# A change to a kernel

A Trainium2 kernel in raw Bass for eight cores. Each change is traced through the code before it is run; then its result is given, and at the end why.

## The inputs

From the reference program:

~~~python
kernel_name = 'mk_prb_d1_jaxref_1024_2ffdf8'
def setup_inputs(seed: int = 0):
    np.random.seed(seed)
    _w = jnp.asarray
    def _L0_attn_setup():
        import jax, jax.numpy as jnp
        import numpy as np
        D_MODEL = 1024
        D_STATE = 128
        D_CONV = 4
        EXPAND = 2
        HEADDIM = 64
        D_INNER = EXPAND * D_MODEL
        NHEADS = D_INNER // HEADDIM
        CONV_DIM = D_INNER + 2 * D_STATE
        D_IN_PROJ = 2 * D_INNER + 2 * D_STATE + NHEADS
        EPS = 1e-05
        B, L = (2, 4096)
        key = jax.random.key(seed)
        ks = jax.random.split(key, 8)
        return {'x': jax.random.normal(ks[0], (B, L, D_MODEL), dtype=jnp.float32), 'in_proj_w': jax.random.normal(ks[1], (D_MODEL, D_IN_PROJ), dtype=jnp.float32) * 0.02, 'conv_w': jax.random.normal(ks[2], (D_CONV, CONV_DIM), dtype=jnp.float32) * 0.2, 'conv_b': jnp.zeros((CONV_DIM,), dtype=jnp.float32), 'norm_w': jnp.ones((D_INNER,), dtype=jnp.float32), 'out_proj_w': jax.random.normal(ks[3], (D_INNER, D_MODEL), dtype=jnp.float32) * 0.02, 'dt_bias': jax.random.normal(ks[4], (NHEADS,), dtype=jnp.float32) * 0.1, 'A_log': jax.random.normal(ks[5], (NHEADS,), dtype=jnp.float32) * 0.1, 'D': jnp.ones((NHEADS,), dtype=jnp.float32)}
    _L0_attn_in = _L0_attn_setup()
    def _L0_ffn_setup():
        import jax, jax.numpy as jnp
        import numpy as np
        NUM_EXPERTS = 8
        TOP_K = 2
        N_EMBD = 1024
        B, T = (4, 2048)
        key = jax.random.key(seed)
        k_x, k_g, k_e = jax.random.split(key, 3)
        x = jax.random.normal(k_x, (B, T, N_EMBD), dtype=jnp.float32)
        scale = 1.0 / np.sqrt(N_EMBD)
        gate_w = jax.random.uniform(k_g, (NUM_EXPERTS, N_EMBD), dtype=jnp.float32, minval=-scale, maxval=scale)
        expert_w = jax.random.uniform(k_e, (NUM_EXPERTS, N_EMBD, N_EMBD), dtype=jnp.float32, minval=-scale, maxval=scale)
        return {'x': x, 'gate_w': gate_w, 'expert_w': expert_w}
    _L0_ffn_in = _L0_ffn_setup()
    _d = {
        "L0_attn_x": _L0_attn_in["x"],
        "L0_attn_in_proj_w": _L0_attn_in["in_proj_w"],
        "L0_attn_conv_w": _L0_attn_in["conv_w"],
        "L0_attn_conv_b": _L0_attn_in["conv_b"],
        "L0_attn_norm_w": _L0_attn_in["norm_w"],
        "L0_attn_out_proj_w": _L0_attn_in["out_proj_w"],
        "L0_attn_dt_bias": _L0_attn_in["dt_bias"],
        "L0_attn_A_log": _L0_attn_in["A_log"],
        "L0_attn_D": _L0_attn_in["D"],
        "L0_ffn_gate_w": _L0_ffn_in["gate_w"],
        "L0_ffn_expert_w": _L0_ffn_in["expert_w"],
    }
    _x0 = _d["L0_attn_x"]
    _d["L0_attn_x"] = jax.random.normal(jax.random.fold_in(jax.random.key(seed), 1), (8, 2048, 1024), dtype=_x0.dtype)
    del _x0
    return _d
~~~

## The kernel

This version passes the check below. Parts that the changes do not touch are left out, as marked.

~~~python
import numpy as np
import ml_dtypes
import concourse.bass as bass
import concourse.mybir as mybir
from concourse.bass_utils import run_bass_kernel_spmd
from contextlib import ExitStack
F32 = mybir.dt.float32
BF16 = mybir.dt.bfloat16
U32 = mybir.dt.uint32
I32 = mybir.dt.int32
BF = ml_dtypes.bfloat16
AF = mybir.ActivationFunctionType
ALU = mybir.AluOpType
AX = mybir.AxisListType
L = 2048
D = 1024
DI = 2048
NH = 32
HP = 64
NCH = 16
# ... lines 21 to 27 stand in the diff
C_CW = 0
# ... lines 29 to 34 left out
C_J128 = 210
# ... lines 36 to 51 stand in the diff
    return 8 + (n - 16) // 2, (n - 16) % 2
def z_after(n):
    return 2 * (n - 7) if n >= 8 else 0
class Ring:
# ... lines 56 to 58 left out
    def add(self, key):
        self.of[key] = self.n
        self.n += 1
def transpose_uses():
# ... lines 63 to 65 left out
    for n in range(NXU):
        if n < 8:
            r.add(("xn", 8 + n))
        if n == 11:
            r.add(("seg", 0))
# ... lines 71 to 78 stand in the diff
                   dynamic_dma_scratch_size=2048)
    d = {}
    def di(name, shape, dt):
        d[name] = nc.dram_tensor(name, shape, dt, kind="ExternalInput").ap()
    di("x", [L, D], F32)
    di("wx", [18, 128, NK * 128], F32)
    di("wz", [4, 128, NK * 512], F32)
    di("wdg", [128, NK * 40], F32)
    di("wo", [16, 128, D], F32)
    di("we", [NE, 128, NK * D], F32)
# ... lines 89 to 95 stand in the diff
    tp = transpose_uses()
    with ExitStack() as top:
        E = top.enter_context
        def sem(name):
            return E(nc.semaphore(name))
        cf_ld = sem("cf_ld")
        id_ld = sem("id_ld")
        cb_ld = sem("cb_ld")
# ... lines 104 to 111 left out
        xn_act = sem("xn_act")
        xn_pool = sem("xn_pool")
        xn_tr = sem("xn_tr")
# ... lines 115 to 117 left out
        xh_mm = sem("xh_mm")
# ... lines 119 to 123 left out
        sx_st = [sem("sx_st%d" % i) for i in range(3)]
# ... lines 125 to 131 stand in the diff
        dt_a = sem("dt_a")
# ... lines 133 to 140 left out
        rank_ev = sem("rank_ev")
# ... lines 142 to 150 stand in the diff
        ys_st = [sem("ys_st%d" % i) for i in range(3)]
# ... lines 152 to 178 left out
        def at(name, cols, dt, off):
            return nc.alloc_sbuf_tensor_at(name, [128, cols], dt, offset=off)
        o = base
        CF = at("CF", C_END, F32, o)
        o += C_END * 4 + 56
        o = (o + 63) // 64 * 64
        CB = at("CB", B_END, BF16, o)
# ... lines 186 to 198 left out
        PU1 = at("PU1", NCH, U32, o)
# ... lines 200 to 207 stand in the diff
        o += 64
# ... lines 209 to 228 left out
        BGO = o
# ... lines 230 to 232 left out
        ZST = [at("ZST%d" % i, 512, BF16, BGO + 6144 + i * 1024)
               for i in range(2)]
        o += L * 4
        XNO = o
        XN = at("XN", NK * L, BF16, XNO)
# ... lines 238 to 243 left out
        def room(k, e):
            return WEO + (k * NE + e) * D * 2
# ... lines 246 to 248 left out
        XNT = [at("XNT%d" % i, D, BF16, room(i % 8, 6 + i // 8))
# ... lines 250 to 255 left out
        LOG = at("LOG", 128, F32, r)
        EQ = at("EQ", 128, F32, r + 512)
        PRI = at("PRI", 128, F32, r + 1024)
        M1 = at("M1", 128, F32, r + 1536)
        r = room(5, 5)
        M2 = at("M2", 128, F32, r)
# ... lines 262 to 269 stand in the diff
        TOP2 = at("TOP2", NCH, F32, r + 1344)
        MXP = at("MXP", NCH, F32, r + 1408)
        DLT = at("DLT", NCH, F32, r + 1472)
        NCNT = at("NCNT", 8, F32, r + 1536)
# ... lines 274 to 283 stand in the diff
        p += 3 * 2048
        WZO = p
        WZ = [at("WZ%d" % i, NK * 512, BF16, p + i * 8192) for i in range(2)]
        p += 16384
        XB = [at("XB%d" % i, 1028, BF16, p + i * 2112) for i in range(2)]
# ... lines 289 to 308 stand in the diff
            size = cols * (4 if dt == F32 else 2)
# ... lines 310 to 334 left out
        PA = E(nc.psum_tensor([128, 2048], F32))
        PT = E(nc.psum_tensor([128, 1024], F32))
        PZ = E(nc.psum_tensor([128, 1024], F32))
        PTB = PT[:].bitcast(BF16)
        ident = CB[:, B_ID:B_ID + 128]
        def v3(ap, a):
            return ap.rearrange("p (a b) -> p a b", a=a)
        def mid(ap, n, m):
            return ap.to_broadcast([128, m, n]).transpose([0, 2, 1])
        def inner(ap, n, m):
            return ap.to_broadcast([128, n, m])
        def tpb(key, bf=False):
            b = tp.of[key] % 2
            if bf:
                return PTB[:, b * 1024:(b + 1) * 1024]
            return PT[:, b * 512:(b + 1) * 512]
        STORED = [n for n in range(NXU) if unit(n)[0] >= 2]
        sx_no = {n: i for i, n in enumerate(STORED)}
        def read_out(key):
            kind, i = key
            if kind == "xn":
                return xn_ev, i + 1
            if kind == "seg":
# ... lines 358 to 364 stand in the diff
            if n >= 2:
                event, count = read_out(tp_order[n - 2])
                e.wait_ge(event, count)
        def wt_of(ft):
# ... lines 369 to 371 left out
        def silu_out(n):
            ft, half = unit(n)
# ... lines 374 to 378 left out
        def prog_sync(e):
# ... lines 380 to 382 left out
            def store_x(n):
                m = sx_no[n]
                ft, half = unit(n)
                e.wait_ge(silu, n + 1)
                e.dma_start(out=sxd[(ft - 2) * 128:(ft - 1) * 128,
                                    half * D:(half + 1) * D],
                            in_=SXF[m % 3][:]).then_inc(sx_st[m % 3], 16)
            def store_z(u):
# ... lines 391 to 401 stand in the diff
            for c in range(1, 8):
                tokens(c)
            e.dma_start(out=CF[:], in_=d["cf"]).then_inc(cf_ld, 16)
            e.dma_start(out=CB[:, 128:], in_=d["cb"][:, 128:]
# ... lines 406 to 411 stand in the diff
                if 8 <= n < NXU:
                    store_z(z_after(n - 1))
                    store_z(z_after(n - 1) + 1)
            for u in range(z_after(NXU - 1), NZU):
                store_z(u)
            def out_weights(kt):
                if kt == 0:
                    e.wait_ge(z_mm, NZU)
                if kt >= 2:
# ... lines 421 to 436 stand in the diff
                e.dma_start(out=ysd[s * 128:(s + 1) * 128, :], in_=YST[b][:]
# ... lines 438 to 444 stand in the diff
                e.dma_start_transpose(
                    out=v3(SX[b][:], 1), in_=sxd[:, c * 128:(c + 1) * 128]
# ... lines 447 to 452 stand in the diff
            def chunk_res(c):
                b = c % 3
                if c >= 3:
# ... lines 456 to 482 stand in the diff
                    chunk_x(c + 3)
                    chunk_z(c + 3)
# ... lines 485 to 491 left out
        def prog_gpsimd(e):
            def proj_weights(ft):
                b, nth = wt_of(ft)
                if nth > 1:
                    e.wait_ge(xh_mm, 16 + 2 * (ft - 3 - 8) + 2)
                e.dma_start(out=WT[b][:], in_=d["wx"][ft]
                            ).then_inc(wt_ld[b], 16)
# ... lines 499 to 503 left out
            def expert(i):
                for k in range(NK):
                    e.dma_start(out=WE[k][:, i * D:(i + 1) * D],
                                in_=d["we"][i][:, k * D:(k + 1) * D]
                                ).then_inc(we_ld, 16)
            def rstd_of(c):
                e.wait_ge(ln_st, c + 1)
                e.tensor_scalar(RSTD[:, c:c + 1], MV[:, 2 * c + 1:2 * c + 2],
                                EPS, None, ALU.add).then_inc(rstd, 1)
# ... lines 513 to 516 left out
            def shift_of(c):
# ... lines 518 to 528 stand in the diff
            e.memset(HALO[:], 0.0).then_inc(zero, 1)
# ... lines 530 to 538 left out
            for c in range(8, NCH, 2):
# ... lines 540 to 542 left out
                e.tensor_scalar(XNT[c][:], XR[c][:], MV[:, 2 * c:2 * c + 1],
                                RSTD[:, c:c + 1], ALU.subtract, ALU.mult
                                ).then_inc(xn_pool, 1)
            z_weights(0)
            for ft in (8, 9, 10):
# ... lines 548 to 578 stand in the diff
                    for i in range(3):
# ... lines 580 to 582 left out
                e.indirect_dma_start(
                    out=Y1[b][:], out_offset=None, in_=ysd,
                    in_offset=bass.IndirectOffsetOnAxis(
                        ap=PU1[:, c:c + 1], axis=0)).then_inc(y1_ld[b], 16)
                e.indirect_dma_start(
                    out=Y2[b][:], out_offset=None, in_=ysd,
                    in_offset=bass.IndirectOffsetOnAxis(
                        ap=PU2[:, c:c + 1], axis=0)).then_inc(y2_ld[b], 16)
            e.wait_ge(e_mm, NSLOT)
            gather(0)
            gather(1)
            for c in range(NCH):
                e.wait_ge(ssq, c + 1)
                e.tensor_scalar(RMS[:, c:c + 1], SS[:, c:c + 1], EPS, None,
                                ALU.add).then_inc(ms_eps, 1)
# ... lines 598 to 602 left out
        def prog_tensor(e):
            def xn_transpose(c):
                if c < 8:
                    e.wait_ge(xn_act, c + 1)
                elif c % 2:
                    e.wait_ge(xn_act, 8 + (c - 7) // 2)
# ... lines 609 to 652 left out
            def z_proj(u):
# ... lines 654 to 665 left out
                li.then_inc(z_mm, 1)
            def segments():
                e.wait_ge(dt_a, 1)
                tp_wait(e, ("seg", 0))
                e.matmul(tpb(("seg", 0)), CF[:, C_MSEG:C_MSEG + 128], DTA[:],
                         start=True, stop=True).then_inc(seg_mm, 1)
                tp_wait(e, ("seg", 1))
# ... lines 673 to 678 left out
            def ranks():
                e.wait_ge(cb_ld, 16)
                e.wait_ge(sel, 1)
                tp_wait(e, ("rank", 0))
                dst = tpb(("rank", 0))
                e.matmul(dst[:, 0:128], CB[:, B_LTS:B_LTS + 128], MSUM[:],
                         start=True, stop=False)
                for c in range(NCH - 1):
                    m = NCH - 1 - c
                    e.matmul(v3(dst[:, (c + 1) * 8:128], m),
                             CB[:, B_ONE:B_ONE + 128],
                             mid(MSUM[:, c * 8:(c + 1) * 8], m, 8),
                             start=False, stop=(c == NCH - 2))
                for c in range(NCH):
                    li = e.matmul(dst[:, 128:136], CB[:, B_ONE:B_ONE + 128],
# ... lines 694 to 699 stand in the diff
                    dt_gate(c - 1)
            for n in range(NXU):
# ... lines 702 to 710 left out
                if n == 11:
# ... lines 712 to 717 stand in the diff
                tp_wait(e, ("g", q4))
                dst = tpb(("g", q4))
                e.wait_ge(silu, 10)
                for j in range(4):
                    c = 4 * q4 + j
                    li = e.matmul(dst[:, j * 128:(j + 1) * 128],
                                  BFM[:, c * 128:(c + 1) * 128],
# ... lines 725 to 730 stand in the diff
                if s < 2:
# ... lines 732 to 738 stand in the diff
                               max_val=(NE - 1) * D)
                held = e.get_value_cache()
                for k in range(NK):
                    for j in range(2):
# ... lines 743 to 749 stand in the diff
                            (first + j * 512) * 2 + (WEO + k * 16384)).val)
                e.free_register(held.lookup(first * 2).val)
                e.free_register(held.lookup(first + 512).val)
                e.free_register(held.lookup((first + 512) * 2).val)
# ... lines 754 to 760 stand in the diff
                if c == 0 and h == 0:
                    e.wait_ge(e_ev, NSLOT)
                    e.wait_ge(btm_ld, 16)
                if 2 * c + h > 0:
                    e.wait_ge(s_new, 2 * c + h)
                for j in range(2):
                    if c > 0:
                        o_ = h * 1024 + j * 512
                        e.matmul(PA[:, j * 512:(j + 1) * 512], ident,
                                 S[c % 2][:, o_:o_ + 512],
                                 start=True, stop=False)
                for j in range(2):
                    o_ = h * 1024 + j * 512
                    li = e.matmul(PA[:, j * 512:(j + 1) * 512],
                                  BTM[:, c * 128:(c + 1) * 128],
                                  DTX[c % 2][:, o_:o_ + 512],
                                  start=(c == 0), stop=True)
                li.then_inc(p_mm, 1)
            def y_half(c, h):
                if c == NCH - 1:
                    e.wait_ge(dtx, c + 1)
                    e.wait_ge(s_new, 2 * c)
                if c == 0 and h == 0:
                    e.wait_ge(g_ev, 4)
                if 2 * c + h > 0:
                    e.wait_ge(yb_ev, 2 * c + h)
                for j in range(2):
                    if c > 0:
                        o_ = h * 1024 + j * 512
                        e.matmul(PA[:, 1024 + j * 512:1536 + j * 512],
                                 CFM[:, c * 128:(c + 1) * 128],
                                 S[c % 2][:, o_:o_ + 512],
                                 start=True, stop=False)
                for j in range(2):
                    o_ = h * 1024 + j * 512
                    li = e.matmul(PA[:, 1024 + j * 512:1536 + j * 512],
                                  GT[:, c * 128:(c + 1) * 128],
                                  DTX[c % 2][:, o_:o_ + 512],
                                  start=(c == 0), stop=True)
                li.then_inc(y_mm, 1)
# ... lines 801 to 807 stand in the diff
                    li = e.transpose(PTB[:, k * 128:(k + 1) * 128],
                                     GGN[c % 2][:, k * 128:(k + 1) * 128],
                                     ident)
                    if k % 8 == 7:
                        li.then_inc(yt_tr, 1)
            def out_proj(c):
                if c == 0:
                    e.wait_ge(z_ev, NZU)
                    e.wait_ge(wo_cast, 16)
                else:
                    e.wait_ge(fin, c)
                for k in range(16):
                    if k % 8 == 0:
                        e.wait_ge(yt_ev, 2 * c + k // 8 + 1)
                    for j in range(2):
                        e.matmul(PZ[:, j * 512:(j + 1) * 512],
                                 GTT[c % 2][:, k * 128:(k + 1) * 128],
                                 WOUT[:, k * D + j * 512:
                                      k * D + (j + 1) * 512],
                                 start=(k == 0), stop=False)
                e.wait_ge(u_sum, c + 1)
                for j in range(2):
                    li = e.matmul(PZ[:, j * 512:(j + 1) * 512], ident,
# ... lines 831 to 849 stand in the diff
                e.wait_ge(nbias, n)
                e.wait_ge(x_ld[c], 16)
                e.activation(XNT[c][:], XR[c][:], AF.Identity,
                             scale=RSTD[:, c:c + 1], bias=NB[:, c:c + 1]
                             ).then_inc(xn_act, 1)
            def xn_out(c):
                e.wait_ge(xn_tr, c + 1)
# ... lines 857 to 859 left out
            def x_out(n):
                ft, half = unit(n)
                b = n % 2
                ps = PA[:, b * 1024:(b + 1) * 1024]
                e.wait_ge(xh_mm, n + 1)
                if n >= 2:
                    e.wait_ge(conv, n - 1)
                if half == 0:
                    e.copy(HALO[:, (1 + ft) * 4:(2 + ft) * 4],
                           ps[:, 1020:1024]).then_inc(halo, 1)
                    e.copy(XB[b][:, 0:4], HALO[:, 0:4])
                else:
                    e.wait_ge(halo, ft + 1)
                    e.copy(XB[b][:, 0:4], HALO[:, (1 + ft) * 4:(2 + ft) * 4])
                e.copy(XB[b][:, 4:1028], ps).then_inc(xb_ev, 1)
# ... lines 875 to 880 left out
            def x_silu(n):
# ... lines 882 to 885 left out
                e.activation(silu_out(n), ACC[n % 2][:], AF.Silu
# ... lines 887 to 895 stand in the diff
                e.wait_ge(dl_mm, NCH)
                for h in range(2):
                    src = v3(PZ[:, h * 512:h * 512 + 320], 8)
                    e.copy(v3(DTR[:], NCH)[:, h * 8:(h + 1) * 8, :],
                           src[:, :, 0:32])
                    li = e.copy(v3(LOG[:], NCH)[:, h * 8:(h + 1) * 8, :],
                                src[:, :, 32:40])
                li.then_inc(dl_ev, 1)
# ... lines 904 to 943 left out
            for u in range(z_after(NXU - 1), NZU):
                z_out(u)
            def out_weight(kt):
                e.wait_ge(wo_ld[kt % 2], 16 * (kt // 2 + 1))
# ... lines 948 to 955 stand in the diff
                    e.wait_ge(t1, 2 * (c - 1) + h + 1)
                e.copy(YB[:, h * 1024:(h + 1) * 1024],
                       PA[:, 1024:2048]).then_inc(yb_ev, 1)
# ... lines 959 to 982 left out
# ... lines 983 to 993 stand in the diff
        def prog_vector(e):
            def stats(c):
                e.wait_ge(x_ld[c], 16)
                e.drain()
                e.bn_stats(BST[:, 0:6], XR[c][:, 0:512])
                e.bn_stats(BST[:, 6:12], XR[c][:, 512:1024])
                e.drain()
                e.bn_aggr(MV[:, 2 * c:2 * c + 2], BST[:]).then_inc(ln_st, 1)
            def x_conv(n):
                ft, half = unit(n)
# ... lines 1004 to 1006 left out
                for t in range(1, 4):
                    if t > 1:
                        e.drain()
                    li = e.scalar_tensor_tensor(
# ... lines 1011 to 1013 left out
                li.then_inc(conv, 1)
            def first_of(m, mask):
                e.drain()
                e.tensor_tensor(v3(EQ[:], NCH), v3(m, NCH),
                                inner(MXP[:], NCH, 8), ALU.is_equal)
                e.drain()
# ... lines 1020 to 1022 left out
                e.drain()
# ... lines 1024 to 1053 left out
            def dt_second():
# ... lines 1055 to 1057 left out
                e.drain()
# ... lines 1059 to 1063 left out
                e.drain()
                e.reciprocal(W1[:], W1[:])
                e.drain()
# ... lines 1067 to 1071 left out
            def positions():
                e.wait_ge(rank_mm, 1)
                ps = tpb(("rank", 0))
                e.tensor_copy(NCNT[:], ps[:, 128:136])
                e.drain()
# ... lines 1077 to 1079 left out
                e.drain()
                e.reduce_sum(SLT[:], v3(CMP[:, 0:128], 8), axis=AX.X)
# ... lines 1082 to 1096 stand in the diff
                                mid(SBAS[:], NCH, 8), ALU.add
                                ).then_inc(rank_ev, 1)
                e.drain()
# ... lines 1100 to 1125 stand in the diff
                e.drain()
                e.reduce_sum(ESF[:, 0:40], v3(CMP[:], 40)[:, :, 0:7],
                             axis=AX.X)
# ... lines 1129 to 1134 stand in the diff
            e.tensor_copy(DVB[:], CF[:, C_DV:C_DV + NH])
            for n in range(NXU):
# ... lines 1137 to 1142 left out
                if n == 11:
# ... lines 1144 to 1156 stand in the diff
                                ALU.mult).then_inc(g_ev, 1)
            def slot_out(s):
                e.wait_ge(e_mm, s + 1)
# ... lines 1160 to 1164 left out
            def decay_x(c):
# ... lines 1166 to 1169 left out
                if c == 1:
                    e.wait_ge(e_mm, NSLOT)
                if c >= 2:
                    e.wait_ge(y_mm, 2 * (c - 1))
                e.tensor_tensor(v3(DTX[c % 2][:], HP), v3(SX[b][:], HP),
                                mid(DTER[:, c * NH:(c + 1) * NH], HP, NH),
                                ALU.mult).then_inc(dtx, 1)
# ... lines 1177 to 1180 left out
            def state_new(c, h):
                e.wait_ge(p_mm, 2 * c + h + 1)
                sl = slice(h * 1024, (h + 1) * 1024)
                e.tensor_tensor(v3(S[(c + 1) % 2][:, sl], 32),
                                v3(PA[:, 0:1024], 32),
                                mid(WST[:, c * NH:(c + 1) * NH], 32, NH),
                                ALU.mult).then_inc(s_new, 1)
            def decay_y(c, h):
                e.wait_ge(yb_ev, 2 * c + h + 1)
                sl = slice(h * 1024, (h + 1) * 1024)
                e.tensor_tensor(v3(T1[:, sl], 32), v3(YB[:, sl], 32),
                                mid(EC[:, c * NH:(c + 1) * NH], 32, NH),
                                ALU.mult).then_inc(t1, 1)
            def gating(c):
                b = c % 3
                e.drain()
# ... lines 1197 to 1200 left out
                e.drain()
                e.tensor_tensor(GG[c % 2][:], T2[:], SZ[b][:], ALU.mult
                                ).then_inc(gate, 1)
            def expert_sum(c):
                b = c % 3
                e.wait_ge(u1_ev, c + 1)
                e.wait_ge(y2_ld[b], 16 * (c // 3 + 1))
                if c >= 2:
                    e.wait_ge(o_mm, c - 1)
                e.scalar_tensor_tensor(U[c % 2][:], Y2[b][:], W2[:, c:c + 1],
                                       U1[:], ALU.mult, ALU.add
                                       ).then_inc(u_sum, 1)
            def finish(c):
                b = c % 3
                e.wait_ge(o_mm, c + 1)
                e.wait_ge(xc_ld[b], 16 * (c // 3 + 1))
                if c >= 2:
                    e.wait_ge(out_st[c % 2], 16 * (c // 2))
                e.tensor_tensor(OST[c % 2][:], PZ[:], XC[b][:], ALU.add
                                ).then_inc(fin, 1)
            for s in range(NSLOT):
                slot_out(s)
# ... lines 1223 to 1229 stand in the diff
                    decay_y(c, 0)
# ... lines 1231 to 1234 left out
                    gating(c)
# ... lines 1236 to 1245 stand in the diff
            blk.scalar(prog_scalar)
# ... lines 1247 to 1252 left out
def _consts(conv_w, conv_b, norm_w, dt_bias, a_log, dvec):
    pm = _perm()
    ch = np.concatenate([DI + np.arange(256), pm])
    cf = np.zeros((128, C_END), np.float32)
# ... lines 1257 to 1264 left out
    cf[:, C_J128:C_J128 + 16] = 128 * np.arange(16)
    a, b = np.meshgrid(np.arange(8), np.arange(8), indexing="ij")
    cf[:, C_LT8:C_LT8 + 64] = (b < a).reshape(-1)
# ... lines 1268 to 1274 stand in the diff
    cf[:, C_MAFT:C_MAFT + 128] = 1.0 - m64
    cf[:, C_MMID:C_MMID + 128] = m64
    cb = np.zeros((128, B_END), BF)
    cb[:, B_ID:B_ID + 128] = np.eye(128)
# ... lines 1279 to 1284 stand in the diff
                L0_attn_A_log, L0_attn_D, L0_ffn_gate_w, L0_ffn_expert_w):
    def f32(a):
        return np.asarray(a, dtype=np.float32)
# ... lines 1288 to 1294 left out
    wxbc = np.concatenate([wi[:, 2 * DI:2 * DI + 256], wi[:, DI:2 * DI][:, pm]],
                          axis=1)
    wdg = np.concatenate([wi[:, 2 * DI + 256:], f32(L0_ffn_gate_w).T], axis=1)
    we = f32(L0_ffn_expert_w).transpose(0, 2, 1)
    cf, cb = _consts(f32(L0_attn_conv_w), f32(L0_attn_conv_b),
# ... lines 1300 to 1309 left out
        cf=cf, cb=cb)
# ... lines 1311 to 1317 left out
~~~

## The check

Each version is built for the chip and then run in the instruction-level simulator with its race detector on. The run must end, and the outputs must be finite and agree with the reference within bounds. A version can fail by a data race, a semaphore race, a deadlock, NaN or inf, wrong values, a read of memory that it has not written, or a refusal by the build. The simulator fills memory that was never written with NaN and refuses most reads of bytes that still belong to an earlier tile.

## Change 1, to the kernel above

~~~diff
--- before.py
+++ after.py
@@ -21,7 +21,6 @@
 NK = 8
 NE = 8
 NSLOT = 39
-NPAD = 7
 EPS = 1e-5
 NXU = 36
 NZU = 64
@@ -36,16 +35,19 @@
 C_LT8 = 226
 C_LE8 = 290
 C_IOTS = 354
-C_IOTP = 394
-C_MSEG = 402
-C_MAFT = 530
-C_MMID = 658
-C_END = 786
+C_J128S = 394
+C_IOTP = 434
+C_CHK = 435
+C_MSEG = 451
+C_MAFT = 579
+C_MMID = 707
+C_END = 835
 B_ID = 0
 B_LTS = 128
 B_ONE = 256
 B_MLE = 384
-B_END = 512
+B_IOT = 512
+B_END = 640
 def unit(n):
     if n < 16:
         return n % 8, n // 8
@@ -71,8 +73,12 @@
             r.add(("seg", 1))
         if n == 12:
             r.add(("rank", 0))
+        if n == 16:
+            r.add(("ids", 0))
     for q in range(4):
         r.add(("g", q))
+    for s in range(NSLOT):
+        r.add(("slot", s))
     return r
 def build_nc():
     nc = bass.Bass("TRN2", target_bir_lowering=False,
@@ -89,7 +95,7 @@
     di("cf", [128, C_END], F32)
     di("cb", [128, B_END], BF16)
     out = nc.dram_tensor("out", [L, D], F32, kind="ExternalOutput").ap()
-    xsd = nc.dram_tensor("xsd", [NSLOT * 128, D], BF16, kind="Internal").ap()
+    xnd = nc.dram_tensor("xnd", [L, D], BF16, kind="Internal").ap()
     ysd = nc.dram_tensor("ysd", [NSLOT * 128, D], BF16, kind="Internal").ap()
     sxd = nc.dram_tensor("sxd", [DI, L], BF16, kind="Internal").ap()
     szd = nc.dram_tensor("szd", [NCH, 128, DI], BF16, kind="Internal").ap()
@@ -125,7 +131,7 @@
         btm_ld = sem("btm_ld")
         z_mm = sem("z_mm")
         z_ev = sem("z_ev")
-        z_st = [sem("z_st%d" % i) for i in range(3)]
+        z_st = [sem("z_st%d" % i) for i in range(4)]
         a_neg = sem("a_neg")
         dt_abs = sem("dt_abs")
         dt_sp = sem("dt_sp")
@@ -142,9 +148,14 @@
         route = sem("route")
         zero = sem("zero")
         mhalf = sem("mhalf")
-        xs_sc = sem("xs_sc")
+        xnd_st = sem("xnd_st")
+        hot = sem("hot")
+        ids_mm = sem("ids_mm")
+        ids_ev = sem("ids_ev")
         g_mm = sem("g_mm")
         g_ev = sem("g_ev")
+        st_tr = sem("st_tr")
+        st_ev = sem("st_ev")
         xs_ld = [sem("xs_ld%d" % i) for i in range(3)]
         e_mm = sem("e_mm")
         e_ev = sem("e_ev")
@@ -200,8 +211,8 @@
         o += 64
         PU2 = at("PU2", NCH, U32, o)
         o += 64
-        PADU = at("PADU", 16, U32, o)
-        o += 64
+        IDX = at("IDX", 40, U32, o)
+        o += 192
         ESI = at("ESI", 64, I32, o)
         o += 256
         SS = at("SS", NCH, F32, o)
@@ -262,8 +273,8 @@
         LG2 = at("LG2", 128, F32, r + 512)
         POS = at("POS", 128, F32, r + 1024)
         MSUM = at("MSUM", 128, BF16, r + 1536)
-        PADF = at("PADF", 8, F32, r + 1792)
-        ANEG = at("ANEG", NH, F32, r + 1856)
+        ANEG = at("ANEG", NH, F32, r + 1792)
+        POSF = at("POSF", 32, F32, r + 1920)
         r = room(6, 5)
         CMP = at("CMP", 320, F32, r)
         TOP1 = at("TOP1", NCH, F32, r + 1280)
@@ -274,10 +285,16 @@
         SLT = at("SLT", 8, F32, r + 1568)
         SBAS = at("SBAS", 8, F32, r + 1600)
         SINC = at("SINC", 8, F32, r + 1632)
-        GAP = at("GAP", 8, F32, r + 1664)
-        GBAS = at("GBAS", 8, F32, r + 1696)
         ESF = at("ESF", 64, F32, r + 1728)
         E2 = at("E2", 512, BF16, room(7, 5))
+        r = room(7, 5) + 1024
+        SLOT = at("SLOT", 32, F32, r)
+        OFFS = at("OFFS", 32, F32, r + 128)
+        IDF = at("IDF", 40, F32, r + 256)
+        HIT = at("HIT", 320, BF16, room(0, 5))
+        HOTP = [at("HOTP%d" % i, D, BF16, room(1 + i, 5)) for i in range(2)]
+        HOTV = [at("HOTV%d" % i, 640, BF16, room(3, 5) if i else
+                   room(0, 5) + 768) for i in range(2)]
         p = o
         WT += [at("WT%d" % (8 + i), NK * 128, BF16, p + i * 2048)
                for i in range(3)]
@@ -289,20 +306,22 @@
         p += 2 * 2112
         ACC = [at("ACC%d" % i, D, F32, p + i * 4096) for i in range(2)]
         p += 8192
-        ZST += [at("ZST2", 512, BF16, p)]
-        p += 1024
+        ZST += [at("ZST%d" % i, 512, BF16, p + (i - 2) * 1024)
+                for i in (2, 3)]
+        p += 2 * 1024
         assert p <= nc.sbuf_usable_end, (p, nc.sbuf_usable_end)
-        XTT = [at("XTT%d" % i, D, BF16, o + i * 2048) for i in range(3)]
+        XST = [at("XST%d" % i, D, BF16, o + i * 2048) for i in range(3)]
         q = WZO
         WOS = [at("WOS%d" % i, D, F32, q + i * 4096) for i in range(2)]
         q += 8192
+        XTT = [at("XTT%d" % i, D, BF16, q + i * 2048) for i in range(2)]
+        q += 2 * 2048
         YST = [at("YST%d" % i, D, BF16, q + i * 2048) for i in range(3)]
         q += 3 * 2048
-        SXO = [q]
-        q += 4096
-        SZO = [q]
-        q += 4096
-        assert q <= p
+        SXO = [q, q + 4096]
+        SZO = [q + 8192]
+        q += 3 * 4096
+        assert q <= nc.sbuf_usable_end
         w = WEO
         def rooms(name, n, cols, dt, first=()):
             nonlocal w
@@ -358,7 +377,11 @@
                 return (seg_exp, wst_ev)[i], 1
             if kind == "rank":
                 return rank_ev, 1
-            return g_ev, i + 1
+            if kind == "ids":
+                return ids_ev, 1
+            if kind == "g":
+                return g_ev, i + 1
+            return st_ev, i + 1
         tp_order = list(tp.of)
         def tp_wait(e, key):
             n = tp.of[key]
@@ -391,11 +414,21 @@
                 blk, c = u // 16, u % 16
                 e.wait_ge(z_ev, u + 1)
                 e.dma_start(out=szd[c, :, blk * 512:(blk + 1) * 512],
-                            in_=ZST[u % 3][:]).then_inc(z_st[u % 3], 16)
+                            in_=ZST[u % 4][:]).then_inc(z_st[u % 4], 16)
             def all_stored():
                 for i in range(3):
                     e.wait_ge(sx_st[i], 16 * (11 if i < 2 else 10))
-                    e.wait_ge(z_st[i], 16 * (22 if i < 1 else 21))
+                for i in range(4):
+                    e.wait_ge(z_st[i], 16 * 16)
+            def store_tokens(c):
+                if c < 8:
+                    e.wait_ge(xn_act, c + 1)
+                elif c % 2:
+                    e.wait_ge(xn_act, 8 + (c - 7) // 2)
+                else:
+                    e.wait_ge(xn_pool, (c - 6) // 2)
+                e.dma_start(out=xnd[c * 128:(c + 1) * 128, :], in_=XNT[c][:]
+                            ).then_inc(xnd_st, 16)
             tokens(0)
             e.dma_start(out=CB[:, 0:128], in_=d["cb"][:, 0:128]
                         ).then_inc(id_ld, 16)
@@ -406,6 +439,8 @@
                         ).then_inc(cb_ld, 16)
             for c in range(8, NCH):
                 tokens(c)
+            for c in range(NCH):
+                store_tokens(c)
             for n in range(NXU + 1):
                 if n >= 1 and n - 1 in sx_no:
                     store_x(n - 1)
@@ -421,16 +456,6 @@
                     e.wait_ge(wo_cast, kt - 1)
                 e.dma_start(out=WOS[kt % 2][:], in_=d["wo"][kt]
                             ).then_inc(wo_ld[kt % 2], 16)
-            def slot_in(s):
-                b = s % 3
-                if s == 0:
-                    e.wait_ge(xs_sc, 16 * (NPAD + 32))
-                    e.wait_ge(xh_mm, NXU)
-                if s >= 3:
-                    e.wait_ge(e_mm, s - 2)
-                e.dma_start_transpose(out=v3(XTT[b][:], NK),
-                                      in_=xsd[s * 128:(s + 1) * 128, :]
-                                      ).then_inc(xs_ld[b], 16)
             def slot_out(s):
                 b = s % 3
                 e.wait_ge(e_ev, s + 1)
@@ -438,7 +463,7 @@
                             ).then_inc(ys_st[b], 16)
             def chunk_x(c):
                 b = c % 3
-                if c == 1:
+                if c == 2:
                     e.wait_ge(e_mm, NSLOT)
                 if c >= 3:
                     e.wait_ge(xd, c - 2)
@@ -447,6 +472,8 @@
                 ).then_inc(sx_ld[b], 16)
             def chunk_z(c):
                 b = c % 3
+                if c == 1:
+                    e.wait_ge(e_mm, NSLOT)
                 if c >= 3:
                     e.wait_ge(gate, c - 2)
                 e.dma_start(out=SZ[b][:], in_=szd[c]).then_inc(sz_ld[b], 16)
@@ -456,27 +483,22 @@
                     e.wait_ge(fin, c - 2)
                 e.dma_start(out=XC[b][:], in_=d["x"][c * 128:(c + 1) * 128, :]
                             ).then_inc(xc_ld[b], 16)
-            slot_in(0)
-            slot_in(1)
-            slot_in(2)
             all_stored()
             e.dma_start_transpose(out=v3(BTM[:], NCH), in_=BFM[:]
                                   ).then_inc(btm_ld, 16)
             for s in range(NSLOT):
                 if s < 16:
                     out_weights(s)
-                if s + 3 < NSLOT:
-                    slot_in(s + 3)
-                if s == 20:
+                if s == 24:
                     chunk_x(0)
                     chunk_z(0)
+                    chunk_x(1)
                 slot_out(s)
-            chunk_x(1)
             chunk_z(1)
+            chunk_x(2)
+            chunk_z(2)
             chunk_res(0)
             chunk_res(1)
-            chunk_x(2)
-            chunk_z(2)
             chunk_res(2)
             for c in range(NCH):
                 if c + 3 < NCH:
@@ -518,11 +540,18 @@
                 e.tensor_scalar(NB[:, c:c + 1], MV[:, 2 * c:2 * c + 1],
                                 RSTD[:, c:c + 1], -1.0, ALU.mult, ALU.mult
                                 ).then_inc(nbias, 1)
-            def scatter(rows, at_):
+            def slot_in(s):
+                if s == 0:
+                    e.wait_ge(ids_ev, 2)
+                    e.wait_ge(xnd_st, 16 * NCH)
+                    e.wait_ge(xh_mm, NXU)
+                if s >= 3:
+                    e.wait_ge(st_tr, s - 2)
                 e.indirect_dma_start(
-                    out=xsd, out_offset=bass.IndirectOffsetOnAxis(
-                        ap=at_, axis=0),
-                    in_=XNT[rows][:], in_offset=None).then_inc(xs_sc, 16)
+                    out=XST[s % 3][:], out_offset=None, in_=xnd,
+                    in_offset=bass.IndirectOffsetOnAxis(
+                        ap=IDX[:, s:s + 1], axis=0)
+                ).then_inc(xs_ld[s % 3], 16)
             e.dma_start(out=WDG[:], in_=d["wdg"]).then_inc(wdg_ld, 16)
             proj_weights(0)
             proj_weights(1)
@@ -548,31 +577,29 @@
                 proj_weights(ft)
             e.wait_ge(xn_act, 12)
             e.wait_ge(xn_pool, 4)
-            for i in range(4):
-                expert(i)
+            expert(0)
+            expert(1)
             z_weights(1)
-            e.wait_ge(route, 1)
-            for c in range(NCH):
-                scatter(c, PU1[:, c:c + 1])
-                scatter(c, PU2[:, c:c + 1])
-            for j in range(NPAD):
-                scatter(j, PADU[:, j:j + 1])
+            expert(2)
+            expert(3)
+            e.wait_ge(xn_tr, NCH)
+            e.wait_ge(xnd_st, 16 * NCH)
+            expert(6)
+            expert(7)
             proj_weights(11)
             z_weights(2)
             expert(4)
             proj_weights(12)
             e.wait_ge(dec, 1)
-            e.wait_ge(route, 2)
+            e.wait_ge(ids_ev, 2)
             expert(5)
-            e.wait_ge(xs_sc, 16 * (NPAD + 32))
-            proj_weights(13)
-            expert(6)
-            proj_weights(14)
-            expert(7)
-            proj_weights(15)
+            for ft in range(13, 16):
+                proj_weights(ft)
             z_weights(3)
             proj_weights(16)
             proj_weights(17)
+            for s in range(NSLOT):
+                slot_in(s)
             def gather(c):
                 b = c % 3
                 if c == 0:
@@ -694,6 +721,18 @@
                                   MSUM[:, c * 8:(c + 1) * 8],
                                   start=(c == 0), stop=(c == NCH - 1))
                 li.then_inc(rank_mm, 1)
+            def slot_ids():
+                tp_wait(e, ("ids", 0))
+                dst = tpb(("ids", 0))[:, 0:80]
+                for g in range(4):
+                    e.wait_ge(hot, g + 1)
+                    for i in range(8):
+                        li = e.matmul(dst, HOTP[g % 2][:, i * 128:
+                                                       (i + 1) * 128],
+                                      HOTV[g % 2][:, i * 80:(i + 1) * 80],
+                                      start=(g == 0 and i == 0),
+                                      stop=(g == 3 and i == 7))
+                    li.then_inc(ids_mm, 1)
             for c in range(8):
                 xn_transpose(c)
                 if c >= 1:
@@ -712,6 +751,8 @@
                     segments()
                 if n == 12:
                     ranks()
+                if n == 16:
+                    slot_ids()
             for u in range(z_after(NXU - 1), NZU):
                 z_proj(u)
             for q4 in range(4):
@@ -725,6 +766,15 @@
                                   CFM[:, c * 128:(c + 1) * 128],
                                   start=True, stop=True)
                 li.then_inc(g_mm, 1)
+            def slot_transpose(s):
+                e.wait_ge(xs_ld[s % 3], 16 * (s // 3 + 1))
+                tp_wait(e, ("slot", s))
+                dst = tpb(("slot", s), True)
+                for k in range(NK):
+                    li = e.transpose(dst[:, k * 128:(k + 1) * 128],
+                                     XST[s % 3][:, k * 128:(k + 1) * 128],
+                                     ident)
+                li.then_inc(st_tr, 1)
             def slot_expert(s):
                 if s == 0:
                     e.wait_ge(we_ld, 16 * NK * NE)
@@ -732,7 +782,7 @@
                     e.wait_ge(acc0, NXU - 1 + s)
                 else:
                     e.wait_ge(e_ev, s - 1)
-                e.wait_ge(xs_ld[s % 3], 16 * (s // 3 + 1))
+                e.wait_ge(st_ev, s + 1)
                 reg = e.alloc_register("slot%d" % s)
                 e.reg_load(reg, ESI[0:1, s:s + 1])
                 first = e.snap(reg, donate=True, min_val=0,
@@ -743,7 +793,7 @@
                         li = e.matmul(
                             PA[:, (s % 2) * 1024 + j * 512:
                                (s % 2) * 1024 + (j + 1) * 512],
-                            XTT[s % 3][:, k * 128:(k + 1) * 128],
+                            XTT[s % 2][:, k * 128:(k + 1) * 128],
                             WE[k][:, bass.ds(first + j * 512, 512)],
                             start=(k == 0), stop=(k == NK - 1))
                         e.free_register(held.lookup(
@@ -754,7 +804,10 @@
                 e.free_register(reg)
                 li.then_inc(e_mm, 1)
             e.wait_ge(route, 2)
+            slot_transpose(0)
             for s in range(NSLOT):
+                if s + 1 < NSLOT:
+                    slot_transpose(s + 1)
                 slot_expert(s)
             def p_half(c, h):
                 e.wait_ge(dtx, c + 1)
@@ -801,7 +854,7 @@
             def y_transpose(c):
                 e.wait_ge(ggn, c + 1)
                 if c == 0:
-                    e.wait_ge(g_ev, 4)
+                    e.wait_ge(st_ev, NSLOT)
                 else:
                     e.wait_ge(yt_ev, 2 * c)
                 for k in range(16):
@@ -831,19 +884,16 @@
                                   U[c % 2][:, j * 512:(j + 1) * 512],
                                   start=False, stop=True)
                 li.then_inc(o_mm, 1)
-            for c in range(NCH + 1):
-                if c < NCH - 1:
-                    p_half(c, 0)
-                if c < NCH:
-                    y_half(c, 0)
-                if c >= 1:
+            for c in range(NCH + 2):
+                for h in range(2):
+                    if c < NCH - 1:
+                        p_half(c, h)
+                    if c < NCH:
+                        y_half(c, h)
+                if 1 <= c <= NCH:
                     y_transpose(c - 1)
-                if c < NCH - 1:
-                    p_half(c, 1)
-                if c < NCH:
-                    y_half(c, 1)
-                if c >= 1:
-                    out_proj(c - 1)
+                if c >= 2:
+                    out_proj(c - 2)
         def prog_scalar(e):
             def normalise(c):
                 n = c + 1 if c < 8 else 8 + (c - 7) // 2
@@ -887,9 +937,9 @@
                              ).then_inc(silu, 1)
             def z_out(u):
                 e.wait_ge(z_mm, u + 1)
-                if u >= 3:
-                    e.wait_ge(z_st[u % 3], 16 * (u // 3))
-                e.activation(ZST[u % 3][:],
+                if u >= 4:
+                    e.wait_ge(z_st[u % 4], 16 * (u // 4))
+                e.activation(ZST[u % 4][:],
                              PZ[:, (u % 2) * 512:(u % 2 + 1) * 512], AF.Silu
                              ).then_inc(z_ev, 1)
             def dt_out():
@@ -948,8 +998,18 @@
                 e.activation(WOUT[:, kt * D:(kt + 1) * D], WOS[kt % 2][:],
                              AF.Identity, scale=CF[:, C_NW + kt:C_NW + kt + 1]
                              ).then_inc(wo_cast, 1)
-            for kt in range(16):
-                out_weight(kt)
+            def slot_t_out(s):
+                e.wait_ge(st_tr, s + 1)
+                if s >= 2:
+                    e.wait_ge(e_mm, s - 1)
+                e.copy(XTT[s % 2][:], tpb(("slot", s), True)
+                       ).then_inc(st_ev, 1)
+            slot_t_out(0)
+            for s in range(NSLOT):
+                if s + 1 < NSLOT:
+                    slot_t_out(s + 1)
+                if 2 <= s < 18:
+                    out_weight(s - 2)
             def y_out(c, h):
                 e.wait_ge(y_mm, 2 * c + h + 1)
                 if c >= 1:
@@ -983,11 +1043,11 @@
             for c in range(NCH + 1):
                 if c < NCH:
                     y_out(c, 0)
+                    y_out(c, 1)
                 if c >= 1:
                     yt_out(c - 1, 0)
                     yt_out(c - 1, 1)
                 if c < NCH:
-                    y_out(c, 1)
                     weigh(c)
                     square(c)
                     gate_norm(c)
@@ -1082,15 +1142,10 @@
                 e.drain()
                 e.tensor_tensor(v3(CMP[:, 0:64], 8), mid(SLT[:], 8, 8),
                                 v3(CF[:, C_LT8:C_LT8 + 64], 8), ALU.mult)
-                e.scalar_tensor_tensor(GAP[:], SLT[:], 128.0, NCNT[:],
-                                       ALU.mult, ALU.subtract)
                 e.drain()
                 e.reduce_sum(SBAS[:], v3(CMP[:, 0:64], 8), axis=AX.X)
-                e.tensor_tensor(v3(CMP[:, 64:128], 8), mid(GAP[:], 8, 8),
-                                v3(CF[:, C_LT8:C_LT8 + 64], 8), ALU.mult)
                 e.drain()
                 e.tensor_tensor(SINC[:], SBAS[:], SLT[:], ALU.add)
-                e.reduce_sum(GBAS[:], v3(CMP[:, 64:128], 8), axis=AX.X)
                 e.tensor_scalar(SBAS[:], SBAS[:], 128.0, None, ALU.mult)
                 e.drain()
                 e.tensor_tensor(v3(POS[:], NCH), v3(ps[:, 0:128], NCH),
@@ -1100,26 +1155,11 @@
                 e.tensor_tensor(M1[:], M1[:], POS[:], ALU.mult)
                 e.tensor_tensor(M2[:], M2[:], POS[:], ALU.mult)
                 e.drain()
-                e.reduce_sum(TOP1[:], v3(M1[:], NCH), axis=AX.X)
-                e.reduce_sum(TOP2[:], v3(M2[:], NCH), axis=AX.X)
-                e.drain()
-                e.tensor_copy(PU1[:], TOP1[:])
-                e.tensor_copy(PU2[:], TOP2[:])
-                e.tensor_tensor(v3(CMP[:, 0:56], NPAD), mid(GBAS[:], NPAD, 8),
-                                inner(CF[:, C_IOTP:C_IOTP + NPAD], NPAD, 8),
-                                ALU.is_le)
-                e.drain()
-                e.tensor_tensor(v3(CMP[:, 0:56], NPAD), v3(CMP[:, 0:56], NPAD),
-                                mid(NCNT[:], NPAD, 8), ALU.mult)
-                e.drain()
-                e.reduce_sum(PADF[:, 0:NPAD], v3(CMP[:, 0:56], NPAD),
-                             axis=AX.X)
-                e.drain()
-                e.tensor_tensor(PADF[:, 0:NPAD], PADF[:, 0:NPAD],
-                                CF[:, C_IOTP:C_IOTP + NPAD], ALU.add)
-                e.drain()
-                e.tensor_copy(PADU[:, 0:NPAD], PADF[:, 0:NPAD]
-                              ).then_inc(route, 1)
+                e.reduce_sum(POSF[:, 0:16], v3(M1[:], NCH), axis=AX.X)
+                e.reduce_sum(POSF[:, 16:32], v3(M2[:], NCH), axis=AX.X)
+                e.drain()
+                e.tensor_copy(PU1[:], POSF[:, 0:16])
+                e.tensor_copy(PU2[:], POSF[:, 16:32])
                 e.tensor_tensor(v3(CMP[:], 40), mid(SINC[:], 40, 8),
                                 inner(CF[:, C_IOTS:C_IOTS + 40], 40, 8),
                                 ALU.is_le)
@@ -1129,6 +1169,43 @@
                 e.drain()
                 e.tensor_scalar(ESI[:, 0:40], ESF[:, 0:40], float(D),
                                 None, ALU.mult).then_inc(route, 1)
+            def one_hot(g):
+                i8 = slice(g * 8, (g + 1) * 8)
+                e.drain()
+                e.tensor_tensor(v3(CMP[:], 8), inner(POSF[:, i8], 8, 40),
+                                mid(CF[:, C_J128S:C_J128S + 40], 8, 40),
+                                ALU.is_ge)
+                e.drain()
+                e.reduce_sum(SLOT[:, i8], v3(CMP[:], 8), axis=AX.X)
+                e.drain()
+                e.scalar_tensor_tensor(OFFS[:, i8], SLOT[:, i8], -128.0,
+                                       POSF[:, i8], ALU.mult, ALU.add)
+                e.tensor_tensor(v3(HIT[:], 8), inner(SLOT[:, i8], 8, 40),
+                                mid(CF[:, C_IOTS:C_IOTS + 40], 8, 40),
+                                ALU.is_equal)
+                if g >= 2:
+                    e.wait_ge(ids_mm, g - 1)
+                e.drain()
+                e.tensor_tensor(v3(HOTP[g % 2][:], 8),
+                                inner(OFFS[:, i8], 8, 128),
+                                mid(CB[:, B_IOT:B_IOT + 128], 8, 128),
+                                ALU.is_equal)
+                hv = v3(HOTV[g % 2][:], 8)
+                e.tensor_scalar(hv[:, :, 0:40], v3(HIT[:], 8),
+                                CF[:, C_IOTP:C_IOTP + 1], None, ALU.mult)
+                c0 = C_CHK + (g % 2) * 8
+                e.tensor_tensor(hv[:, :, 40:80], v3(HIT[:], 8),
+                                inner(CF[:, c0:c0 + 8], 8, 40), ALU.mult
+                                ).then_inc(hot, 1)
+            def ids_out():
+                e.wait_ge(ids_mm, 4)
+                ps = tpb(("ids", 0))
+                e.tensor_copy(IDF[:], ps[:, 0:40])
+                e.drain()
+                e.scalar_tensor_tensor(IDF[:], ps[:, 40:80], 128.0, IDF[:],
+                                       ALU.mult, ALU.add).then_inc(ids_ev, 1)
+                e.drain()
+                e.tensor_copy(IDX[:], IDF[:]).then_inc(ids_ev, 1)
             for c in range(NCH):
                 stats(c)
             e.wait_ge(cf_ld, 16)
@@ -1144,13 +1221,20 @@
                     dt_third()
                 if n == 12:
                     positions()
+                if n == 13:
+                    e.wait_ge(cb_ld, 16)
+                if 13 <= n < 17:
+                    one_hot(n - 13)
+                if n == 17:
+                    ids_out()
             for q4 in range(4):
                 e.wait_ge(g_mm, q4 + 1)
                 if q4 == 0:
                     e.wait_ge(cb_ld, 16)
                     for i in range(3):
                         e.wait_ge(sx_st[i], 16 * (11 if i < 2 else 10))
-                        e.wait_ge(z_st[i], 16 * (22 if i < 1 else 21))
+                    for i in range(4):
+                        e.wait_ge(z_st[i], 16 * 16)
                 e.tensor_tensor(v3(GT[:, q4 * 512:(q4 + 1) * 512], 4),
                                 v3(tpb(("g", q4)), 4),
                                 mid(CB[:, B_MLE:B_MLE + 128], 4, 128),
@@ -1223,7 +1307,7 @@
                 if s == 35:
                     decay_x(0)
                     skip_x(0)
-            for c in range(NCH + 1):
+            for c in range(NCH + 2):
                 if c < NCH - 1:
                     state_new(c, 0)
                 if c < NCH:
@@ -1236,10 +1320,10 @@
                 if c + 1 < NCH:
                     decay_x(c + 1)
                     skip_x(c + 1)
-                if c < NCH:
-                    expert_sum(c)
-                if c >= 1:
-                    finish(c - 1)
+                if 1 <= c <= NCH:
+                    expert_sum(c - 1)
+                if c >= 2:
+                    finish(c - 2)
         with nc.Block() as blk:
             blk.tensor(prog_tensor)
             blk.vector(prog_vector)
@@ -1268,7 +1352,9 @@
     cf[:, C_LE8:C_LE8 + 64] = (b <= a).reshape(-1)
     cf[:, C_IOTS:C_IOTS + 40] = np.arange(40)
     j = np.arange(128)
-    cf[:, C_IOTP:C_IOTP + 8] = j[:, None] + 128 * np.arange(8)[None]
+    cf[:, C_J128S:C_J128S + 40] = 128 * (1 + np.arange(40))
+    cf[:, C_IOTP] = j
+    cf[:, C_CHK:C_CHK + 16] = np.arange(16)
     le = (j[:, None] <= j[None, :]).astype(np.float32)
     m64 = np.repeat((j <= 64).astype(np.float32)[:, None], 128, 1)
     cf[:, C_MSEG:C_MSEG + 128] = le - m64
@@ -1279,6 +1365,7 @@
     cb[:, B_LTS:B_LTS + 128] = j[:, None] < j[None, :]
     cb[:, B_ONE:B_ONE + 128] = 1
     cb[:, B_MLE:B_MLE + 128] = le
+    cb[:, B_IOT:B_IOT + 128] = j[None, :]
     return cf, cb
 def make_inputs(L0_attn_x, L0_attn_in_proj_w, L0_attn_conv_w, L0_attn_conv_b,
                 L0_attn_norm_w, L0_attn_out_proj_w, L0_attn_dt_bias,
~~~

### Trace

1. Hunks in order.
- Constants: NPAD goes; C_J128S, C_CHK and B_IOT come; C_IOTP shrinks to one column.
- `transpose_uses`: ("ids", 0) at n == 16, and 39 "slot" keys after the "g" keys.
- DRAM: `xsd` becomes `xnd` [2048, 1024].
- Semaphores: four `z_st`; `xs_sc` becomes `xnd_st`, `hot`, `ids_mm`, `ids_ev`; `st_tr`, `st_ev` are added.
- SBUF: IDX, POSF, SLOT, OFFS, IDF, HIT, HOTP, HOTV, XST, a fourth ZST; XTT, SXO and SZO move.
- `read_out`: new kinds.
- Sync: modulus 4, `store_tokens`, `slot_in` removed, chunk loads reordered.
- GpSimd: scatters replaced by gathers; expert loads reordered.
- Tensor: `slot_ids`, `slot_transpose`, a wait on `st_ev`, shifted tail.
- Scalar: modulus 4, `slot_t_out`, interleaved `out_weight`, reordered tail.
- Vector: pad arithmetic removed from `positions`; `one_hot`, `ids_out`, shifted tail.
- Host constants follow.

2. PSUM ring. Keys: 16 xn are 0 to 15, seg 16 and 17, rank 18, ids 19, g 20 to 23, slot s is 24 + s. ids uses bank 1 after seg 1 (`wst_ev` 1). g 1 uses bank 1 after `ids_ev` 1, which the second and last read of `ps` in `ids_out` increments. Slot 0 waits `g_ev` 3, slot 1 `g_ev` 4, slot 2 `st_ev` 1. A bf16 slot view is 1024 × 2 = 2048 bytes, one bank. `y_transpose(0)` takes both banks after `st_ev` 39. Each reuse waits for its reader.

3. Id arithmetic. Does the product give the right token? SLOT counts thresholds 128·(1+s) not above the position, so it is floor(pos/128); OFFS is the remainder. HOTP is 8 × 128 bf16, HOTV is 8 × 80. The matmul sums p in columns 0 to 39 and the chunk in 40 to 79, with `c0 = C_CHK + (g % 2) * 8` giving chunks 0–7, 8–15, 0–7, 8–15. All values are at most 127, exact in bf16. Empty places give id 0, a written row of `xnd`. Start is set once (g 0, i 0) and nothing else is issued into that bank between the groups.

4. One-hot buffers. HIT occupies 0–639 of room(0,5), HOTV0 768–2047 of it; HOTP0, HOTP1 and HOTV1 have rooms (1,5), (2,5), (3,5). Group 2 rewrites HOTP0 after `e.wait_ge(ids_mm, g - 1)`, value 1. Drains stand between SLOT, OFFS/HIT and HOTV. Expert 5, which overwrites these rooms, follows `e.wait_ge(ids_ev, 2)`. What the other allocations of lines 250–255 put in these rooms is left out.

5. Does tensor at n = 16 wait on a vector that waits on tensor? Vector calls `one_hot(3)` in its own trip 16, and `slot_ids` follows tensor's unit 16, so the needed unit is already issued. Group 2 needs `ids_mm` 1, which tensor gives once `hot` is 1. `ids_out` at n = 17 needs only those four groups. The printed lines show no cycle here.

6. GpSimd order. Experts 6 and 7 overwrite XNT after `xn_tr` 16 and `xnd_st` 256, so both readers have finished. Expert 4 lost its wait on `route` 1. It now follows `proj_weights(11)`, which waits `xh_mm` 16 + 0 + 2 = 18; unit 17 comes after `slot_ids`, hence after `hot` 4, which is after `positions`. That lost wait is replaced by a later point. `proj_weights(13)` waits 22 and is needed at unit 26, so no stall forms.

7. ZST. 64 units over 4 buffers make 16 stores each; u = 4 waits 16, u = 63 waits 240, and the totals of 256 match `16 * 16`.

8. Space at the moved tail: q ends at WZO + 8192 + 4096 + 6144 + 12288 = WZO + 30720. p ends at WZO + 16384 + 4224 + 8192 + 3072 = WZO + 31872. So q stays below p. The absolute base is left out; growth of p's start is about 600 bytes and p gains 1024.

9. Removed blocks and their semaphores. `xs_sc` has no remaining printed waiter. The removed pad block ended in
`e.tensor_copy(PADU[:, 0:NPAD], PADF[:, 0:NPAD]` / `).then_inc(route, 1)`.
What counted on it? In the earlier version `route` reached 1 there and 2 at the ESI write. Waiters were the scatters (`route` 1), GpSimd before `expert(5)` (`route` 2), and tensor before the slots (`route` 2).

10. After the change GpSimd no longer waits on `route`. The new lines `e.tensor_copy(PU1[:], POSF[:, 0:16])` and `e.tensor_copy(PU2[:], POSF[:, 16:32])` carry no increment. The hunk is complete: 3 context lines, 5 new, 3 context make its stated 11. The ESI write still has `None, ALU.mult).then_inc(route, 1)`. `positions` runs once, at n == 12. So `route` ends at 1.

11. Tensor still has, unchanged, `e.wait_ge(route, 2)` just before `slot_transpose(0)`. Could an omitted line supply the second increment? Before the change the scatters read PU1, PU2 and PADU behind `route` 1 alone; any earlier increment would have let them run before the positions were written. One after the ESI write would be a third that none of the printed waits needs. No printed line supplies it.

12. Consequence. Tensor finishes the 36 x units, the 64 z units and four g groups, then stops with `route` at 1. `st_tr` stays 0, so scalar stops at `slot_t_out(0)` on `st_tr` 1. GpSimd issues gathers 0, 1, 2 and stops at slot 3 on `st_tr` 1. Vector stops in `slot_out(0)` on `e_mm` 1. Sync stops at `slot_out(0)` on `e_ev` 1, having issued out_weights(0). No engine can raise `route` again.

13. Remaining places, briefly. XST lies over WT8 to WT10, and the gathers wait `xh_mm` 36. XTT lies over WZ; its first copy needs `st_tr` 1, issued after all z matmuls. XTT reuse waits `e_mm` s − 1, and XST reuse `st_tr` s − 2. The shifted tail lies after the stop.

14. Weighing. No printed line shows an earlier race or refusal; the total space could not be formed. The missing second increment is certain on every schedule and leaves all engines waiting. The forecast is a hang at tensor's wait on `route` 2.

Verdict before the run: it deadlocks (chance of passing: 4 in 100).

### Result

The version deadlocked.

~~~text
DeadlockException: Deadlock detected!
simulate(): machine quiescent with 5 timeline(s) still parked — deadlock:
  Core 0: PE is stuck at I-1947 (EventSemaphore, just before kernel.py:774): route (Sem172) is 1 and must be >= 2. Everything found on this core that adds to it has run; DVE I-6061 (TensorScalarPtr, kernel.py:1170) is the last in program order.
  Core 0: PL is stuck at I-8108 (EventSemaphore, just before kernel.py:550): st_tr (Sem181) is 0 and must be >= 1. PE I-1957 (Matmult, kernel.py:774) would add 1, but comes 10 instructions after I-1947, where PE is stuck; 38 more instructions would add to it.
  Core 0: DVE is stuck at I-6292 (EventSemaphore, just before kernel.py:1246): e_mm (Sem186) is 0 and must be >= 1. PE I-2025 (Matmult, kernel.py:793) would add 1, but comes 59 instructions after I-1947, where PE is stuck; 38 more instructions would add to it.
  Core 0: SP is stuck at I-8616 (EventSemaphore, just before kernel.py:462): e_ev (Sem187) is 0 and must be >= 1. DVE I-6293 (TensorCopy, kernel.py:1246) would add 1, but comes 1 instruction after I-6292, where DVE is stuck; 38 more instructions would add to it.
  Core 0: ACT is stuck at I-7438 (EventSemaphore, just before kernel.py:1005): st_tr (Sem181) is 0 and must be >= 1. PE I-1957 (Matmult, kernel.py:774) would add 1, but comes 10 instructions after I-1947, where PE is stuck; 38 more instructions would add to it.
~~~

## Trying a fix

Steps 9 to 12 found this: PE is parked at `route` 1 against 2, and DVE's TensorScalarPtr, the ESI write, was the last increment. The repair must count that remaining increment. Lowering the tensor wait suffices, since `route` 1 now already marks ESI written.

~~~diff
--- before.py
+++ after.py
@@ -804,5 +804,5 @@
                 e.free_register(reg)
                 li.then_inc(e_mm, 1)
-            e.wait_ge(route, 2)
+            e.wait_ge(route, 1)
             slot_transpose(0)
             for s in range(NSLOT):
~~~

The only printed increment of `route` sits on the ESI write, so a wait for 1 still orders `reg_load` after it and can now pass. The slot loop and shifted tail then run for the first time. Their printed waits show no cycle: `out_proj(c - 2)` needs `u_sum`, `yt_ev` and `fin` from the preceding trip. The risk left is a count in unprinted lines, or an overlap among the moved XTT, YST, SX and SZ buffers. Chance of passing: 84 in 100.

The patched version passed the check.

The run confirms the cure: tensor passes its wait, the slots and the shifted tail finish, and the outputs agree with the reference; the patched version was not run on a chip. The wait still covers the ESI write, so the patch adds no order and gives up no part of the change. The printed lines show no other place to mend. No run tested the tail or the moved buffers alone, so no single hunk of those is proven.

## Why change 1 failed

The rule that decides the case is in the code and the message: a threshold above the sum of increments is never met. Before the change the pad block supplied the first of two increments, so tensor's threshold of 2 stood for the ESI write. The Trainium skill's page on debugging hangs lists an unsatisfiable set of semaphore waits as a kernel-level hang, so a chip would hang too (not run).

The trace in hindsight. The forecast before the first run was right. Steps 9 to 12 decided it. One figure is false: step 8 counts 3072 bytes for the last addition to p, but the code has `p += 2 * 1024`, so p ends at WZO + 30848, not WZO + 31872; q at WZO + 30720 still stays below it, by 128 bytes. Recounted: slot keys at 24 + s, the `proj_weights` threshold 18 for `ft` 11, 256 per `z_st`, q's offset 30720 from WZO. Step 11 bridged left-out lines by inference; the message settles it. Steps 4 and 8 leave room contents and the absolute space total to unseen lines; the patched version, which differs only in the wait, shows that the check does not object to them.

To carry over. When a change removes an increment of a counted semaphore, alone or with a deleted block, sum the increments that remain and compare them with every wait threshold still in the code, on the other engines too.
